# A change to a kernel

A Trainium2 kernel in raw Bass. Each change is traced through the code before it is run; then its result is given, and at the end why.

## The inputs

From the reference program:

~~~python
kernel_name = 'mk_adaln_d1_jaxref_r8_11a09c'
~~~

The reference program's inputs, by name, type and shape:

~~~text
L0_attn_x: float32 [8, 1024, 128]
L0_attn_mask: int32 [4, 256]
L0_attn_Wq: float32 [128, 128]
L0_attn_bq: float32 [128]
L0_attn_Wk: float32 [128, 128]
L0_attn_bk: float32 [128]
L0_attn_Wv: float32 [128, 128]
L0_attn_bv: float32 [128]
L0_attn_Wo: float32 [128, 128]
L0_attn_bo: float32 [128]
L0_ffn_gate_w: float32 [8, 128]
L0_ffn_lb_bias: float32 [8]
L0_ffn_expert_gate_w: float32 [8, 64, 128]
L0_ffn_expert_up_w: float32 [8, 64, 128]
L0_ffn_expert_down_w: float32 [8, 128, 64]
L0_ffn_shared_gate_w: float32 [128, 128]
L0_ffn_shared_up_w: float32 [128, 128]
L0_ffn_shared_down_w: float32 [128, 128]
L0_c: float32 [8, 128]
L0_wmod: float32 [128, 768]
~~~

## The kernel

This version passes the check below. Parts that the changes do not touch are left out, as marked.

~~~python
from contextlib import ExitStack
import concourse.bass as bass
from concourse import mybir
F32 = mybir.dt.float32
F32R = mybir.dt.float32r
BF16 = mybir.dt.bfloat16
ALU = mybir.AluOpType
ACT = mybir.ActivationFunctionType
AX_X = mybir.AxisListType.X
ts = bass.ts
P = 128
CPB = 8
HEADS, HD = 16, 8
HV = HD + 1
FV = HEADS * HV
KVW = HEADS * HD * HV
THIRDS = [(0, 6), (6, 11), (11, 16)]
UNITS = 5
MASKED_OUT = -1.0e30
LN_EPS = 1e-5
MOST = 3.0e38
ABOVE = 3.4e38
def at(b, c, lag):
    while lag > c:
        b, c = b - 1, c + CPB
    return b, c - lag, b * CPB + (c - lag)
def adaln_block(nc, x_in, wq, bq, wk, bk, wv, bv, wo, bo, gate_w, lb_bias, eg_w, eu_w, ed_w,
                sg_w, su_w, sd_w, cond, wmod, out):
    B, S, D = x_in.shape
    E, I, _ = eg_w.shape
    NCH = B * S // P
    assert D == P and S == CPB * P and E * I == (UNITS - 1) * P and D == HEADS * HD
    XCH = NCH + 2
    TILES = B * 2
    with ExitStack() as ctx:
        def sb(name, shape, dt=F32):
            return ctx.enter_context(nc.sbuf_tensor(name, shape, dt))
        def bank(name):
            return ctx.enter_context(nc.psum_tensor(name, [P, 512], F32))
        def sem(name):
            return ctx.enter_context(nc.semaphore(name))
        x_all = sb("x_all", [P, XCH * P])
# ... lines 43 to 55 left out
        ident = sb("ident", [P, P])
# ... lines 57 to 64 left out
        def ss(name, shape, dt=F32):
            return setup.enter_context(nc.sbuf_tensor(name, shape, dt))
# ... lines 67 to 74 left out
        def sr(name, shape, dt=F32):
            return router.enter_context(nc.sbuf_tensor(name, shape, dt))
# ... lines 77 to 83 left out
        def sa(name, shape, dt=F32):
            return attention.enter_context(nc.sbuf_tensor(name, shape, dt))
        w_qkv = sa("w_qkv", [P, 3 * P])
        w_o = sa("w_o", [P, P])
        w_o_ga = sa("w_o_ga", [P, P])
# ... lines 89 to 102 left out
        ones_b = sa("ones_b", [P, P], BF16)
# ... lines 104 to 109 left out
        gabo_parts = sa("gabo_parts", [P, B * D], BF16)
# ... lines 111 to 136 left out
        valT = sa("valT", [P, 2, P])
# ... lines 138 to 148 left out
        ps_q = bank("ps_q")
        ps_i = bank("ps_i")
# ... lines 151 to 172 left out
        def split_row(dve, part, row, rows, n, done, base):
            for k in range(3):
                src = row if k == 0 else rest
                nc.vector.tensor_copy(part(k), src[0:rows, 0:n]).then_inc(done, 1)
                dve.wait_ge(done, base + 2 * k + 1)
                if k < 2:
                    nc.vector.tensor_copy(hop[0:rows, 0:n], part(k)).then_inc(done, 1)
                    dve.wait_ge(done, base + 2 * k + 2)
                    nc.vector.tensor_tensor(rest[0:rows, 0:n], src[0:rows, 0:n], hop[0:rows, 0:n],
                                            ALU.subtract).then_inc(s["rest_done"], 1)
                    rest_count[0] += 1
                    dve.wait_ge(s["rest_done"], rest_count[0])
# ... lines 185 to 187 left out
        SH = UNITS - 1
        UPR = 2 * UNITS
        PARTS = (0, NCH - CPB, NCH)
        CHOICE_OPS = 14
        ROUTER_OPS = 2 * CHOICE_OPS + 9
        def unit(i):
            return (i, SH) if i < 2 else divmod(i - 2, SH)
        def pair_par(c):
            return ((c - 1) // 2 + 1) % 2 if c else 0
        def pair_cols(b, c):
            if isinstance(b, int):
                step_no = b * CPB + c
                return (0 if step_no + 2 < NCH else 2), (4 if step_no >= 6 else 2)
            return 0, 4
        def stat_before(pair):
            if isinstance(pair, int):
                return sum(2 if p < 4 or p > NCH // 2 else 4 for p in range(pair))
            return 4 * pair - 8
        def valid(n):
            return not isinstance(n, int) or 0 <= n < NCH
        def wait_count(eng, name, value, cap=None):
            if isinstance(value, int):
                if cap is not None:
                    value = min(value, cap)
                if value <= 0:
                    return
            eng.wait_ge(s[name], value)
        @block.sync
        def _(sp):
            def load(dst, src, done):
                sp.dma_start(dst, src).then_inc(done, 16)
            x_rows = x_in.rearrange("b (c p) d -> b p c d", p=P)
            out_rows = out.rearrange("b (t c p) d -> b t p c d", p=P, c=4)
            def x_batch(b):
                return x_all[:, ts(b, CPB * P)].rearrange("p (c d) -> p c d", d=D)
# ... lines 223 to 261 left out
        def _(pool):
            n = [0]
            def made(ins, wait=True):
                ins.then_inc(s["const_ident"], 1)
                n[0] += 1
                if wait:
                    pool.wait_ge(s["const_ident"], n[0])
            made(nc.gpsimd.memset(ident[:], 0.0))
            made(nc.gpsimd.affine_select(out=ident[:], in_=ident[:], compare_op=ALU.not_equal, fill=1.0,
                                         base=0, pattern=[[-1, P]], channel_multiplier=1))
            def norm_factors(pair, par, lo, hi):
                if isinstance(pair, int) and pair == 0:
                    pool.wait_ge(s["dve_const"], 2)
                pool.wait_ge(s["agg_done"], stat_before(pair) + hi - lo)
                wait_count(pool, "ln_done", pair)
                nc.gpsimd.tensor_tensor(ve[:, lo:hi], agg[:, par, lo:hi, 1], eps[:, lo:hi], ALU.add)\
                    .then_inc(s["ve_done"], 1)
                pool.wait_ge(s["ve_done"], pair + 1)
# ... lines 280 to 288 left out
            def step(b, c):
                _, c2, n2 = at(b, c, 2)
                if not isinstance(n2, int) or 0 <= n2 < NCH:
                    pool.wait_ge(s["elu_done"], n2 + 1)
                    pool.wait_ge(s["v_done"], n2 + 1)
                    if not isinstance(n2, int) or n2 >= 2:
                        pool.wait_ge(s["C_done"], 3 * n2 - 3)
                    k_b = qk[:, c2 % 4, P:2 * P].rearrange("p (h d o) -> p h d o", h=HEADS, o=1)
                    v_b = v_aug[:, c2 % 4].rearrange("p h (o m) -> p h o m", o=1)
                    shape = [P, HEADS, HD, HV]
                    nc.gpsimd.tensor_tensor(kv[:, c2 % 2, :].rearrange("p (h d m) -> p h d m", h=HEADS, d=HD),
                                            k_b.broadcast_to(shape), v_b.broadcast_to(shape),
                                            ALU.mult).then_inc(s["kv_done"], 1)
                if c % 2 == 1 and (not isinstance(b, int) or b * CPB + c - 1 <= NCH + 4):
                    lo, hi = pair_cols(b, c - 1)
                    norm_factors(b * 4 + c // 2 + 1, (c // 2 + 1) % 2, lo, hi)
                b3, c3, n = at(b, c, 3)
                if valid(n) and c3 < CPB - 1:
                    pool.wait_ge(s["s_read"], 7 * b3 + c3 + 1)
                    wait_count(pool, "inter_done", 7 * b3 + c3 - 1)
                    nc.gpsimd.tensor_tensor(s_bd[:, c3 % 2, :], s_full[:], head_mask[:], ALU.mult)\
                        .then_inc(s["sbd_done"], 1)
                b8, c8, u = at(b, c, 8)
                if valid(u):
                    pool.wait_ge(s["h2T_done"], u + 1)
                    if not isinstance(b8, int) or b8 > 0:
                        pool.wait_ge(h2_stored[c8 // 4], b8 * 32)
                    nc.gpsimd.tensor_tensor(lo_w[:, c8, :], h2T_w[:, c8 % 2, :], hi_w[:, c8, :].bitcast(F32),
                                            ALU.subtract).then_inc(s["h2w_free"], 1)
            norm_factors(0, 0, 0, 2)
            made(nc.gpsimd.tensor_copy(ident_b[:], ident[:]))
            made(nc.gpsimd.memset(tri[:], 1.0))
            made(nc.gpsimd.affine_select(out=tri[:], in_=tri[:], compare_op=ALU.is_ge, fill=0.0,
# ... lines 322 to 334 left out
            made(nc.gpsimd.iota(order[:], pattern=[[-1, E]], base=E, channel_multiplier=0,
                                allow_small_or_imprecise_dtypes=True))
            made(nc.gpsimd.memset(x_all[:, NCH * P:], 0.0))
            nc.gpsimd.memset(ones_f[:], 1.0).then_inc(s["const_all"], 1)
            for c in range(CPB):
# ... lines 340 to 342 left out
                    step(b, c)
            for c in range(CPB):
                step(B, c)
            for n in range(2):
                pool.wait_ge(s["hi_done"], n + 1)
                nc.gpsimd.tensor_tensor(hid_lo[:, n, :], hid[:, n, :], hid_hi[:, n, :].bitcast(F32),
                                        ALU.subtract).then_inc(s["lo_done"], 1)
        @block.tensor
        def _(pe):
            mm = nc.tensor.matmul
            pe.wait_ge(c_loaded, 32)
            pe.wait_ge(s["const_ident"], 2)
            nc.tensor.transpose(ps_t[:, 0:B], cond_sb[:], ident[0:B, 0:B]).then_inc(s["setup_pe"], 1)
            pe.wait_ge(s["setup_dve"], 3)
            for k in (0, 1, 3, 4, 5):
                last = mm(ps_a[:, k * B:(k + 1) * B], wmod_sb[:, ts(k, D)], condT[:, 2, :], start=True, stop=True)
            last.then_inc(s["setup_pe"], 1)
            last = mm(ps_q[0:B, 0:D], condT[:, 2, :], wmod_sb[:, ts(2, D)], start=True, stop=True)
            last.then_inc(s["setup_pe"], 1)
            pe.wait_ge(s["setup_act"], 3)
            pe.wait_ge(w_loaded, 128)
            pe.wait_ge(s["dve_const"], 1)
            pe.wait_ge(s["setup_dve"], 10)
            def step(b, c):
                _, c1, r = at(b, c, 1)
                if valid(r):
                    pe.wait_ge(s["hT_done"], r + 1)
                    wait_count(pe, "elu_done", r)
                    wait_count(pe, "v_done", r)
                    mm(ps_a[:, 0:3 * P], ones_b[:], bias_parts[:], start=True, stop=False)
                    mm(ps_a[:, 0:3 * P], hT[:, c1 % 2, :], w_qkv[:], start=False, stop=True)\
                        .then_inc(s["qkv_done"], 1)
                _, c3, q = at(b, c, 3)
                _, c5, v = at(b, c, 5)
                if valid(q):
                    pe.wait_ge(s["elu_done"], q + 1)
                if valid(q) or valid(v):
                    wait_count(pe, "qT_done", q, NCH)
                    wait_count(pe, "valT_done", v)
                if valid(q):
                    nc.tensor.transpose(ps_q[:, 0:P], qk[:, c3 % 4, 0:P], ident[:]).then_inc(s["qT_ps"], 1)
                if valid(v):
                    pe.wait_ge(s["norm_done"], v + 1)
                    nc.tensor.transpose(ps_q[:, P:2 * P], val[:, c5 % 2, :], ident[:]).then_inc(s["valT_ps"], 1)
                _, c0, a = at(b, c, 0)
                _, c8, u = at(b, c, 8)
                if valid(u):
                    pe.wait_ge(s["xn2_done"], u + 1)
                    wait_count(pe, "hT_done", a, NCH)
                    wait_count(pe, "logits_done", u)
                    nc.tensor.transpose(ps_t[:, 128:256], xn2[:, c8 % 2, :], ident[:]).then_inc(s["xn2T_ps"], 1)
                b3, c3, n = at(b, c, 3)
                if valid(n):
                    pe.wait_ge(s["kv_done"], n + 1)
                    for k, (h0, h1) in enumerate(THIRDS):
                        wait_count(pe, "qm_done", 3 * n - 2 + k)
                        w = HD * HV
                        mm(ps_c[k][:, 0:(h1 - h0) * w], tri[:], kv[:, c3 % 2, h0 * w:h1 * w],
                           start=True, stop=True).then_inc(s["C_done"], 1)
                    if c3 < CPB - 1:
                        wait_count(pe, "s_read", 7 * b3 + c3)
                        mm(ps_s[:, 0:FV], qk[:, c3 % 4, P:2 * P], v_aug[:, c3 % 4].rearrange("p h m -> p (h m)"),
                           start=(c3 == 0), stop=True, skip_group_check=True).then_inc(s["ktv_done"], 1)
                if valid(a):
                    pe.wait_ge(s["xn_done"], a + 1)
                    wait_count(pe, "hT_done", a)
                wait_count(pe, "logits_done", u)
                if valid(u):
                    pe.wait_ge(s["h2T_done"], u + 1)
                if valid(a):
                    nc.tensor.transpose(ps_t[:, 0:P], xn[:, c0 % 2, :], ident[:]).then_inc(s["xnT_done"], 1)
                if valid(u):
                    mm(ps_t[:, 256:256 + E], h2T_w[:, c8 % 2, :], rwT[:], start=True, stop=True)\
                        .then_inc(s["logits_ps"], 1)
                b5, c5, m = at(b, c, 5)
                if valid(m) or valid(n):
                    wait_count(pe, "x1_done", m)
                    wait_count(pe, "add_done", 7 * b3 + max(c3 - 1, 0), 7 * B)
                if valid(m):
                    pe.wait_ge(s["valT_done"], m + 1)
                    pe.wait_ge(s["woga_done"], b5 + 1)
                    mm(ps_i[:, 256:384], ones_b[:], gabo_parts[:, ts(b5, D)], start=True, stop=False)
                    mm(ps_i[:, 256:384], valT[:, c5 % 2, :], w_o_ga[:], start=False, stop=True)\
                        .then_inc(s["y_done"], 1)
                if valid(n) and c3 > 0:
                    pe.wait_ge(s["qT_done"], n + 1)
                    pe.wait_ge(s["sbd_done"], 7 * b3 + c3)
                    mm(ps_i[:, 0:FV], qT[:, c3 % 2, :], s_bd[:, (c3 - 1) % 2, :],
                       start=True, stop=True).then_inc(s["inter_done"], 1)
            step(0, 0)
            pe.wait_ge(w2_loaded, 128)
            nc.tensor.transpose(ps_i[:, 384:384 + E], raw_r[:], ident[0:E, 0:E])
            for bank_, shared, raw in ((ps_c[0], 0, raw_g), (ps_c[1], 1, raw_u), (ps_c[2], 2, raw_d)):
                for u in range(UNITS):
                    src = raw[:, u, :] if raw is not raw_d else raw_d[:, ts(u, P)]
                    dst = bank_[:, ts(u, P)] if u < UNITS - 1 else ps_i[:, ts(shared, P)]
                    last = nc.tensor.transpose(dst, src, ident[:])
            last.then_inc(s["setup_pe"], 1)
            step(0, 1)
            pe.wait_ge(s["const_all"], 1)
            pe.wait_ge(s["setup_dve"], 14)
            for half, bank_ in enumerate((ps_q, ps_s)):
                for b in range(4):
                    last = mm(bank_[:, ts(b, D)], spread[:, 4 * half + b, :], g8[:], start=True, stop=True)
            last.then_inc(s["setup_pe"], 1)
            step(0, 2)
            pe.wait_ge(s["setup_act"], 5)
            pe.wait_ge(s["setup_dve"], 16)
            for c in range(3, CPB):
                if c == 5:
                    pe.wait_ge(gabo_moved, 48)
                step(0, c)
            with pe.Fori(1, B) as b:
                for c in range(CPB):
                    step(b, c)
            for c in range(CPB):
                step(B, c)
            pe.wait_ge(s["qm_done"], 3 * NCH)
            pe.wait_ge(s["x1_done"], NCH)
            pe.wait_ge(s["add_done"], 7 * B)
            pe.wait_ge(s["s_read"], 7 * B)
            pe.wait_ge(s["logits_done"], NCH)
            for h in range(2):
                pe.wait_ge(h2_stored[h], 32 * (B - 1))
            def three(out_ps, w_hi, w_lo, x_hi, x_lo, start, stop):
                mm(out_ps, w_hi, x_hi, start=start, stop=False, skip_group_check=True)
                mm(out_ps, w_lo, x_hi, start=False, stop=False, skip_group_check=True)
                return mm(out_ps, w_hi, x_lo, start=False, stop=stop, skip_group_check=True)
            def gate_up(n, i, b):
                t, u = unit(i)
                j = i % 2
                tile = b * 2 + t
                x_hi = h2_hi[:, bass.ds(tile * 512, 512)]
                x_lo = h2_lo[:, bass.ds(tile * 512, 512)]
                wait_count(pe, "silu_done", n - 1)
                last = three(ps_g[j % 2][:], gw_hi[:, u, :], gw_lo[:, u, :], x_hi, x_lo, True, u == UNITS - 1)
                if u < UNITS - 1:
                    pe.wait_ge(s["selT_done"], tile + 1)
                    last = mm(ps_g[j % 2][:], pick[:, u].rearrange("e a i -> e (a i)"), selT[:, t, :],
                              start=False, stop=True, skip_group_check=True)
                last.then_inc(s["g_done"], 1)
                wait_count(pe, "hid_done", n - 1)
                three(ps_u[j % 2][:], uw_hi[:, u, :], uw_lo[:, u, :], x_hi, x_lo, True, True)\
                    .then_inc(s["u_done"], 1)
            def down(n, u, out_no, ob, j, first, last_):
                if isinstance(n, int) and n == 0:
                    pe.wait_ge(s["dwlo_done"], 1)
                pe.wait_ge(s["hi_done"], n + 1)
                if first:
                    wait_count(pe, "osb_done", out_no - 1)
                mm(ps_o[ob][:], dw_hi[:, u, :], hid_hi[:, j % 2, :], start=first, stop=False, skip_group_check=True)
                mm(ps_o[ob][:], dw_lo[:, u, :], hid_hi[:, j % 2, :], start=False, stop=False, skip_group_check=True)
                pe.wait_ge(s["lo_done"], n + 1)
                mm(ps_o[ob][:], dw_hi[:, u, :], hid_lo[:, j % 2, :], start=False, stop=last_,
                   skip_group_check=True).then_inc(s["down_done"], 1)
            def back(out_no, ob):
                pe.wait_ge(s["osb_done"], out_no + 1)
                wait_count(pe, "fin_done", out_no)
                for j in range(4):
                    last = nc.tensor.transpose(ps_x[:, ts(j, P)], o_sb[:, ob, ts(j, P)], ident[:])
                last.then_inc(s["back_done"], 1)
            def choice(no, t):
                pe.wait_ge(s["selw_done"], no + 1)
                wait_count(pe, "selT_done", no)
                for j in range(4):
                    last = nc.tensor.transpose(ps_m[:].bitcast(BF16)[0:E, ts(j, P)], sel_w[:, t, ts(j, E)], ident_b[:])
                last.then_inc(s["selT_ps"], 1)
            choice(0, 0)
# ... lines 511 to 513 left out
            def expert_row(b, first_row, last_row):
                for i in range(UPR):
                    n = b * UPR + i
                    t, u = unit(i)
                    if first_row and i == 2:
                        pe.wait_ge(s["dwhi_done"], 1)
                        pe.wait_ge(s["dwlo_done"], 2)
                    down(n, u, b * 2 + t, t, i, u == SH, u == SH - 1)
                    if i < UPR - 2:
                        gate_up(n + 2, i + 2, b)
                    elif not last_row:
                        gate_up(n + 2, i + 2 - UPR, b + 1)
                    if first_row and i == 1:
                        pe.wait_ge(s["router"], ROUTER_OPS)
                        mm(ps_m[:, 0:2 * E], ones_f[:], tot[:], start=True, stop=True).then_inc(s["tot_ps"], 1)
                    if i == 0 and not first_row:
                        back(b * 2 - 1, 1)
                    if i == 6:
                        back(b * 2, 0)
                    if u == 2 and not last_row:
                        choice(b * 2 + 2 + t, t)
            expert_row(0, True, False)
            for h in range(2):
                pe.wait_ge(h2_stored[h], 32 * B)
            with pe.Fori(1, B - 1) as b:
                expert_row(b, False, False)
            expert_row(B - 1, False, True)
            back(TILES - 1, 1)
        @block.scalar
        def _(act):
            A = nc.scalar.activation
# ... lines 545 to 547 left out
            act.wait_ge(s["setup_pe"], 2)
            A(modT[:, 0:2, :].rearrange("p k b -> p (k b)"), ps_a[:, 0:2 * B], ACT.Copy)
            A(modT[:, 3:6, :].rearrange("p k b -> p (k b)"), ps_a[:, 3 * B:6 * B], ACT.Copy)\
                .then_inc(s["setup_act"], 1)
            act.wait_ge(s["setup_pe"], 3)
            A(g_raw[:], ps_q[0:B, 0:D], ACT.Copy).then_inc(s["setup_act"], 1)
            act.wait_ge(s["setup_dve"], 4)
            def xn1(b, c):
                a_b, a_c, a = b, c, b * CPB + c
                if c == CPB:
                    a_b, a_c, a = b + 1, 0, (b + 1) * CPB
                if isinstance(a, int) and a >= NCH:
                    return
                pair = b * 4 + c // 2
                act.wait_ge(s["ln_done"], pair + 1)
                wait_count(act, "xnT_done", a - 1)
                par, col = (c // 2) % 2, c % 2
                A(xn[:, a_c % 2, :], x_all[:, ts(a, P)], ACT.Identity, bias=nmr[:, par, col:col + 1],
                  scale=rstd[:, par, col:col + 1]).then_inc(s["xn_done"], 1)
            def second_norm(b, c):
                _, c7, w = at(b, c, 7)
                if not valid(w):
                    return
                j = c7 % 2
                pair = b * 4 + (c - 1) // 2 + 1 if c else b * 4
                act.wait_ge(s["ln_done"], pair + 1)
                wait_count(act, "xn2T_ps", w - 1)
                par = pair_par(c)
                A(xn2[:, j, :], x_all[:, ts(w, P)], ACT.Identity, bias=nmr[:, par, 2 + j:3 + j],
                  scale=rstd[:, par, 2 + j:3 + j]).then_inc(s["xn2_done"], 1)
            def step(b, c):
                _, c1, r = at(b, c, 1)
                if valid(r):
                    act.wait_ge(s["qkv_done"], r + 1)
                    bk_, ck_, _ = at(b, c, 5)
                    wait_count(act, "ktv_done", 7 * bk_ + min(ck_ + 1, 7))
                    wait_count(act, "kv_done", r - 3)
                    A(v_aug[:, c1 % 4, :, 0:HD], ps_a[:, 2 * P:3 * P].rearrange("p (h m) -> p h m", m=HD),
                      ACT.Copy).then_inc(s["v_done"], 1)
                    wait_count(act, "elu_done", r - 1)
                    A(e_qk[:, c1 % 2, :], ps_a[:, 0:2 * P], ACT.Exp, bias=neg1[:]).then_inc(s["exp_done"], 1)
                _, c3, q = at(b, c, 3)
                b5, c5, v = at(b, c, 5)
                if valid(v):
                    act.wait_ge(s["valT_ps"], v + 1)
                if valid(q):
                    act.wait_ge(s["qT_ps"], q + 1)
                    wait_count(act, "inter_done", 7 * b5 + c5)
                    A(qT[:, c3 % 2, :], ps_q[:, 0:P], ACT.Copy).then_inc(s["qT_done"], 1)
                if valid(v):
                    wait_count(act, "y_done", v - 1)
                    A(valT[:, c5 % 2, :], ps_q[:, P:2 * P], ACT.Copy).then_inc(s["valT_done"], 1)
                b8, c8, u = at(b, c, 8)
                if valid(u):
                    act.wait_ge(s["xn2T_ps"], u + 1)
                    if c8 == 0:
                        A(mod2[:], modT[:, 3:5, bass.ds(b8, 1)].rearrange("p k o -> p (k o)"), ACT.Copy)\
                            .then_inc(s["mod2_done"], 1)
                        act.wait_ge(s["mod2_done"], b8 + 1)
                    if not isinstance(b8, int) or b8 > 0:
                        act.wait_ge(h2_stored[c8 // 4], b8 * 32)
                    act.wait_ge(s["h2w_free"], u + 1)
                    A(h2T_w[:, c8 % 2, :], ps_t[:, 128:256], ACT.Identity, bias=mod2[:, 0:1], scale=mod2[:, 1:2])
                    A(hi_w[:, c8, :], ps_t[:, 128:256], ACT.Identity, bias=mod2[:, 0:1],
                      scale=mod2[:, 1:2]).then_inc(s["h2T_done"], 1)
                b3, c3, n = at(b, c, 3)
                if valid(n) and c3 < CPB - 1:
                    act.wait_ge(s["ktv_done"], 7 * b3 + c3 + 1)
                    wait_count(act, "sbd_done", 7 * b3 + c3)
                    A(s_full[:], ps_s[:, 0:FV], ACT.Copy).then_inc(s["s_read"], 1)
                _, c0, a = at(b, c, 0)
                if valid(a) and c == 0:
                    A(mod1[:], modT[:, 0:2, bass.ds(b, 1)].rearrange("p k o -> p (k o)"), ACT.Copy)\
                        .then_inc(s["mod1_done"], 1)
                    act.wait_ge(s["mod1_done"], b + 1)
                if not valid(a):
                    second_norm(b, c)
                if valid(u):
                    act.wait_ge(s["logits_ps"], u + 1)
                if valid(a):
                    act.wait_ge(s["xnT_done"], a + 1)
                    wait_count(act, "qkv_done", a - 1)
                    A(hT[:, c0 % 2, :], ps_t[:, 0:P], ACT.Identity, bias=mod1[:, 0:1],
                      scale=mod1[:, 1:2]).then_inc(s["hT_done"], 1)
                if valid(u):
                    A(logits[:, ts(u, E)], ps_t[:, 256:256 + E], ACT.Copy).then_inc(s["logits_done"], 1)
                xn1(b, c + 1)
                if valid(a):
                    second_norm(b, c)
            xn1(0, 0)
            step(0, 0)
            act.wait_ge(s["setup_pe"], 4)
            for hi, bank_, k in ((gw_hi, ps_c[0], 0), (uw_hi, ps_c[1], 1)):
                A(hi[:, 0:UNITS - 1, :].rearrange("p u d -> p (u d)"), bank_[:], ACT.Copy)
                A(hi[:, UNITS - 1, :], ps_i[:, ts(k, P)], ACT.Copy)
            A(dw[:, UNITS - 1, :], ps_i[:, 2 * P:3 * P], ACT.Copy)
            A(dw_hi[:, UNITS - 1, :], ps_i[:, 2 * P:3 * P], ACT.Copy)
            A(rwT[:], ps_i[:, 384:384 + E], ACT.Copy).then_inc(s["setup_act"], 1)
            step(0, 1)
            A(dw[:, 0:UNITS - 1, :].rearrange("p u d -> p (u d)"), ps_c[2][:], ACT.Copy)
            act.wait_ge(s["setup_pe"], 5)
            A(ga_bc[:, 0:512], ps_q[:], ACT.Copy)
            A(ga_bc[:, 512:1024], ps_s[:], ACT.Copy).then_inc(s["setup_act"], 1)
            for c in range(2, CPB):
                step(0, c)
            with act.Fori(1, B) as b:
                for c in range(CPB):
                    step(b, c)
            def exp_of(part):
                act.wait_ge(s["router"], part * CHOICE_OPS + 1)
                cols = slice(PARTS[part] * E, PARTS[part + 1] * E)
                A(gl[1][:, cols], gl[0][:, cols], ACT.Exp, scale=-1.0).then_inc(s["logits_exp"], 1)
            for c in range(CPB):
                step(B, c)
                if c == 1:
                    exp_of(0)
            exp_of(1)
            A(gb_row[:], gbT[:, 0:1], ACT.Copy).then_inc(s["gbrow_done"], 1)
            def silu(n, j):
                act.wait_ge(s["g_done"], n + 1)
                wait_count(act, "hid_done", n - 1)
                A(silu_g[:, j % 2, :], ps_g[j % 2][:], ACT.Silu).then_inc(s["silu_done"], 1)
            def hidden_hi(n, j):
                act.wait_ge(s["hid_done"], n + 1)
                wait_count(act, "down_done", n - 1)
                A(hid_hi[:, j % 2, :], hid[:, j % 2, :], ACT.Copy).then_inc(s["hi_done"], 1)
            def out(out_no, ob, downs, gb):
                act.wait_ge(s["down_done"], downs)
                wait_count(act, "back_done", out_no if ob == 1 else out_no - 1)
                A(o_sb[:, ob, :], ps_o[ob][:], ACT.Identity, scale=gb)\
                    .then_inc(s["osb_done"], 1)
            def choice(no, t, reads):
                act.wait_ge(s["selT_ps"], no + 1)
                wait_count(act, "g_done", reads)
                A(selT[:, t, :], ps_m[0:E, 0:256].bitcast(BF16), ACT.Copy).then_inc(s["selT_done"], 1)
            choice(0, 0, 0)
            silu(0, 0)
            choice(1, 1, 0)
            silu(1, 1)
            def expert_row(b, first_row, last_row):
                for i in range(UPR):
                    n = b * UPR + i
                    t, u = unit(i)
                    if i == 1 and not first_row:
                        act.wait_ge(s["osb_done"], b * 2)
                    if first_row and i == 2:
                        act.wait_ge(s["wm_done"], 1)
                        A(dw_hi[:, 0:SH, :], dw[:, 0:SH, :], ACT.Copy).then_inc(s["dwhi_done"], 1)
                    hidden_hi(n, i)
                    if not (first_row and i == 0) and (i < UPR - 1 or not last_row):
                        silu(n + 1, i + 1)
                    if i == 0 and not first_row:
                        out(b * 2 - 1, 1, n, gb_row[:])
                    if i == 1 and not first_row:
                        A(gb_row[:], gbT[:, bass.ds(b, 1)], ACT.Copy).then_inc(s["gbrow_done"], 1)
                    if i == 6:
                        act.wait_ge(s["gbrow_done"], b + 1)
                        out(b * 2, 0, n, gb_row[:])
                    if u == 3 and not last_row:
                        choice(b * 2 + 2 + t, t, n + 1)
            expert_row(0, True, False)
            with act.Fori(1, B - 1) as b:
                expert_row(b, False, False)
            expert_row(B - 1, False, True)
            out(TILES - 1, 1, UPR * B, gb_row[:])
        @block.vector
        def _(dve):
            V = nc.vector
            V.memset(neg1[:], -1.0)
            V.memset(ones_b[:], 1.0)
            V.memset(v_aug[:], 1.0)
            V.memset(bias_parts[:], 0.0)
            V.memset(gabo_parts[:], 0.0).then_inc(s["dve_const"], 1)
            V.memset(minus_1[:], -1.0).then_inc(s["h2w_free"], 2)
            V.memset(eps[:], LN_EPS)
            V.memset(half_m[:], -0.5).then_inc(s["dve_const"], 1)
            def statistics(cols, chunks):
                for col, chunk in zip(cols, chunks):
                    V.bn_stats(st[:, col, :], x_all[:, chunk]).then_inc(s["stat_done"], 1)
            def mean_var(par, lo, hi):
                for col in range(lo, hi):
                    V.bn_aggr(agg[:, par, col, :], st[:, col, :]).then_inc(s["agg_done"], 1)
            def step(b, c):
                is_reg = not isinstance(b, int)
                no = b * CPB + c
                _, c1, r = at(b, c, 1)
                b3, c3, n = at(b, c, 3)
                b4, c4, v = at(b, c, 4)
                b5, c5, m = at(b, c, 5)
                if valid(r):
                    dve.wait_ge(s["exp_done"], r + 1)
                    wait_count(dve, "kv_done", r - 3)
                    wait_count(dve, "ktv_done", 7 * b5 + min(c5 + 1, 7))
                    wait_count(dve, "qT_ps", r - 3)
                    V.scalar_tensor_tensor(out=qk[:, c1 % 4, :], in0=e_qk[:, c1 % 2, :], scalar=1.0,
                                           in1=ps_a[:, 0:2 * P], op0=ALU.min, op1=ALU.max).then_inc(s["elu_done"], 1)
                def times_q(k):
                    if valid(n):
                        h0, h1 = THIRDS[k]
                        rows = (h1 - h0) * HD
                        dve.wait_ge(s["C_done"], 3 * n + k + 1)
                        V.tensor_tensor(prod[:, h0 * HD * HV:h1 * HD * HV].rearrange("p (r m) -> p r m", m=HV),
                                        ps_c[k][:, 0:rows * HV].rearrange("p (r m) -> p r m", m=HV),
                                        qk[:, c3 % 4, h0 * HD:h1 * HD].rearrange("p (r o) -> p r o", o=1)
                                        .broadcast_to([P, rows, HV]), ALU.mult).then_inc(s["qm_done"], 1)
                num = (nd if c4 > 0 else red)[:].rearrange("p (h m) -> p h m", m=HV)
                wait_count(dve, "red_done", min(n, NCH) if isinstance(n, int) else n)
                times_q(0)
                if valid(v):
                    wait_count(dve, "add_done", 7 * b4 + c4)
                    wait_count(dve, "rec_done", v)
                    V.tensor_scalar(den[:], num[:, :, HD], 1e-6, None, ALU.add).then_inc(s["den_done"], 1)
                times_q(1)
                if valid(v):
                    dve.wait_ge(s["den_done"], v + 1)
                    wait_count(dve, "norm_done", v)
                    V.reciprocal(rec[:], den[:]).then_inc(s["rec_done"], 1)
                times_q(2)
                if valid(v):
                    dve.wait_ge(s["rec_done"], v + 1)
                    wait_count(dve, "valT_ps", v - 1)
                    V.tensor_tensor(val[:, c4 % 2, :].rearrange("p (h m) -> p h m", m=HD), num[:, :, 0:HD],
                                    rec[:].rearrange("p (h o) -> p h o", o=1).broadcast_to([P, HEADS, HD]),
                                    ALU.mult).then_inc(s["norm_done"], 1)
                def attention_out():
                    if not valid(m):
                        return
                    dve.wait_ge(s["y_done"], m + 1)
                    if valid(n) and c3 > 0:
                        dve.wait_ge(s["inter_done"], 7 * b3 + c3)
                    V.tensor_tensor(x_all[:, ts(m, P)], ps_i[:, 256:384], x_all[:, ts(m, P)], ALU.add)\
                        .then_inc(s["x1_done"], 1)
                    if c5 == CPB - 1 and (is_reg or b < B):
                        V.tensor_tensor(w_o_ga[:], w_o[:], ga_bc[:, ts(b, D)], ALU.mult).then_inc(s["woga_done"], 1)
                def sum_over_d():
                    if not valid(n):
                        return
                    dve.wait_ge(s["qm_done"], 3 * n + 3)
                    if c4 == 0:
                        wait_count(dve, "norm_done", n)
                    V.tensor_reduce(red[:].rearrange("p (h m) -> p h m", m=HV),
                                    prod[:].rearrange("p (h d m) -> p h m d", d=HD, m=HV), AX_X, ALU.add)\
                        .then_inc(s["red_done"], 1)
                pairs = c % 2 == 0 and (is_reg or no <= NCH + 4)
                sum_over_d()
                attention_out()
                if pairs:
                    lo, hi = pair_cols(b, c)
                    pair = b * 4 + c // 2 + 1
                    dve.wait_ge(s["agg_done"], stat_before(pair))
                    if lo == 0:
                        statistics((0, 1), (ts(no + 2, P), ts(no + 3, P)))
                    if hi == 4:
                        dve.wait_ge(s["x1_done"], no - 4)
                        statistics((2, 3), (bass.ds(no * P - 6 * P, P), bass.ds(no * P - 5 * P, P)))
                    dve.wait_ge(s["stat_done"], stat_before(pair) + hi - lo)
                    wait_count(dve, "ln_done", pair - 1)
                if valid(n) and c3 > 0:
                    dve.wait_ge(s["red_done"], n + 1)
                    dve.wait_ge(s["inter_done"], 7 * b3 + c3)
                    V.tensor_tensor(nd[:], ps_i[:, 0:FV], red[:], ALU.add).then_inc(s["add_done"], 1)
                if pairs:
                    mean_var((c // 2 + 1) % 2, lo, hi)
            dve.wait_ge(x_loaded[0], 16)
            statistics((0, 1), (ts(0, P), ts(1, P)))
            dve.wait_ge(s["stat_done"], 2)
            mean_var(0, 0, 2)
            dve.wait_ge(s["setup_act"], 1)
            V.tensor_scalar(condT[:, 0, :], condT[:, 0, :], 1.0, None, ALU.add).then_inc(s["setup_dve"], 1)
            dve.wait_ge(s["setup_dve"], 1)
            V.reciprocal(condT[:, 1, :], condT[:, 0, :]).then_inc(s["setup_dve"], 1)
            dve.wait_ge(s["setup_dve"], 2)
            V.tensor_tensor(condT[:, 2, :], ps_t[:, 0:B], condT[:, 1, :], ALU.mult).then_inc(s["setup_dve"], 1)
            dve.wait_ge(s["setup_act"], 2)
            V.tensor_scalar(modT[:, 1, :], modT[:, 1, :], 1.0, None, ALU.add)
            V.tensor_scalar(modT[:, 4, :], modT[:, 4, :], 1.0, None, ALU.add)\
                .then_inc(s["setup_dve"], 1)
            dve.wait_ge(w_loaded, 128)
            V.tensor_scalar(bias_row[0:1, 0:2 * P], bias_row[0:1, 0:2 * P], 1.0, None, ALU.add)\
                .then_inc(s["setup_dve"], 1)
            dve.wait_ge(s["setup_dve"], 5)
            split_row(dve, lambda k: bias_parts[32 * k:32 * k + 1, 0:3 * P], bias_row, 1, 3 * P, s["setup_dve"], 5)
            for c in range(CPB):
                if c == 1:
                    dve.wait_ge(s["setup_act"], 3)
                    V.tensor_scalar(g_sgn[:], g_raw[:], 0.0, 2.0, ALU.is_ge, ALU.mult)
                    V.tensor_scalar(gb_sgn[:], modT[:, 5, :], 0.0, 2.0, ALU.is_ge, ALU.mult).then_inc(s["setup_dve"], 1)
                    dve.wait_ge(s["setup_dve"], 11)
                    V.tensor_scalar(g_sgn[:], g_sgn[:], -1.0, None, ALU.add)
                    V.tensor_scalar(gb_sgn[:], gb_sgn[:], -1.0, None, ALU.add).then_inc(s["setup_dve"], 1)
                    dve.wait_ge(s["setup_dve"], 12)
                    V.tensor_tensor(g_raw[:], g_raw[:], g_sgn[:], ALU.mult)
                    V.tensor_tensor(gbT[:], modT[:, 5, :], gb_sgn[:], ALU.mult).then_inc(s["setup_dve"], 1)
                    dve.wait_ge(s["setup_dve"], 13)
                    V.scalar_tensor_tensor(out=g8[:], in0=g_raw[:], scalar=0.25, in1=g_sgn[:], op0=ALU.max,
                                           op1=ALU.mult)
                    V.scalar_tensor_tensor(out=gbT[:], in0=gbT[:], scalar=0.25, in1=gb_sgn[:], op0=ALU.max,
                                           op1=ALU.mult).then_inc(s["setup_dve"], 1)
                if c == 2:
# ... lines 847 to 851 left out
                    for hi, lo, bank_, k in ((gw_hi, gw_lo, ps_c[0], 0), (uw_hi, uw_lo, ps_c[1], 1)):
                        V.tensor_tensor(lo[:, 0:UNITS - 1, :], bank_[:].rearrange("p (u d) -> p u d", d=P),
                                        hi[:, 0:UNITS - 1, :].bitcast(F32), ALU.subtract)
                        last = V.tensor_tensor(lo[:, UNITS - 1, :], ps_i[:, ts(k, P)],
                                               hi[:, UNITS - 1, :].bitcast(F32), ALU.subtract)
                    last.then_inc(s["setup_dve"], 1)
                if c == 3:
# ... lines 859 to 861 left out
                    dve.wait_ge(s["setup_act"], 5)
                    V.tensor_tensor(w_o_ga[:], w_o[:], ga_bc[:, 0:D], ALU.mult).then_inc(s["woga_done"], 1)
                if c == 6:
                    dve.wait_ge(x_loaded[1], 16)
# ... lines 866 to 872 left out
            def made(ins):
                ins.then_inc(s["router"], 1)
                steps[0] += 1
            def router_op(part, k):
                n0, n1 = (PARTS[part], PARTS[part + 1]) if k < CHOICE_OPS else (0, NCH)
                size = [P, n1 - n0, E]
                def g(i):
                    return gl[i][:, n0 * E:n1 * E].rearrange("p (n e) -> p n e", e=E)
                def m(i):
                    return gm[:, i, n0:n1]
                def over_e(i):
                    return m(i).rearrange("p (n o) -> p n o", o=1).broadcast_to(size)
                order_b = order[:].rearrange("p (o e) -> p o e", o=1).broadcast_to(size)
                sel = sel_m1[:, n0 * E:n1 * E]
                if k == 0:
                    dve.wait_ge(s["logits_done"], n1)
                    made(V.tensor_tensor(g(0), logits[:, n0 * E:n1 * E].rearrange("p (n e) -> p n e", e=E),
                                         lb_bc[:].rearrange("p (o e) -> p o e", o=1).broadcast_to(size), ALU.add))
                    return
                dve.wait_ge(s["router"], steps[0])
                if k == 1:
                    dve.wait_ge(s["logits_exp"], part + 1)
                    made(V.tensor_scalar(g(0), g(1), 1.0, MOST, ALU.add, ALU.min))
                if k in (2, 8):
                    made(V.tensor_reduce(m(k // 8), g(0), AX_X, ALU.min))
# ... lines 898 to 901 left out
                if k in (5, 11):
                    made(V.tensor_reduce(m(2 + k // 8), g(4), AX_X, ALU.max))
                if k in (6, 12):
                    made(V.tensor_tensor(g(2 + k // 8), g(4), over_e(2 + k // 8), ALU.is_equal))
                if k == 7:
                    made(V.scalar_tensor_tensor(out=g(0), in0=g(2), scalar=ABOVE, in1=g(0), op0=ALU.mult,
                                                op1=ALU.add))
                if k == 13:
                    made(V.scalar_tensor_tensor(out=sel.rearrange("p (n e) -> p n e", e=E), in0=g(2), scalar=-1.0,
                                                in1=g(3), op0=ALU.add, op1=ALU.add))
                if k == 14:
                    made(V.reciprocal(gm[:, 0:2, n0:n1], gm[:, 0:2, n0:n1]))
                if k == 15:
                    made(V.scalar_tensor_tensor(out=m(4), in0=m(0), scalar=1e-8, in1=m(1), op0=ALU.add, op1=ALU.add))
                if k == 16:
                    made(V.reciprocal(m(5), m(4)))
# ... lines 918 to 930 left out
            UNTIL = (1, 1, 4, 7, 11, CHOICE_OPS, CHOICE_OPS, CHOICE_OPS)
            for c in range(CPB):
# ... lines 933 to 935 left out
                if c == 5:
                    dve.wait_ge(s["router"], CHOICE_OPS)
                    for q in range(2):
                        V.tensor_copy(sel_w[:, q, :], sel_m1[:, ts(q, 4 * E)]).then_inc(s["selw_done"], 1)
            assert steps[0] == CHOICE_OPS
            def hidden(n, j):
                dve.wait_ge(s["silu_done"], n + 1)
                dve.wait_ge(s["u_done"], n + 1)
                wait_count(dve, "lo_done", n - 1)
                V.tensor_tensor(hid[:, j % 2, :], silu_g[:, j % 2, :], ps_u[j % 2][:], ALU.mult)\
                    .then_inc(s["hid_done"], 1)
            def finish(tile):
                dve.wait_ge(s["back_done"], tile + 1)
                xs = x_all[:, bass.ds(tile * 512, 512)]
                V.tensor_tensor(xs, xs, ps_x[:], ALU.add).then_inc(s["fin_done"], 1)
            def hidden_lo(n, j):
                dve.wait_ge(s["hi_done"], n + 1)
                wait_count(dve, "down_done", n - 1)
                wait_count(dve, "lo_done", n)
                V.tensor_tensor(hid_lo[:, j % 2, :], hid[:, j % 2, :], hid_hi[:, j % 2, :].bitcast(F32),
                                ALU.subtract).then_inc(s["lo_done"], 1)
# ... lines 957 to 1002 left out
_INS = ['L0_attn_x', 'L0_attn_Wq', 'L0_attn_bq', 'L0_attn_Wk', 'L0_attn_bk', 'L0_attn_Wv', 'L0_attn_bv',
# ... lines 1004 to 1006 left out
_OUTS = [((8, 1024, 128), 'float32')]
def kernel(**inputs):
# ... lines 1009 to 1014 left out
    for name in _INS:
        a = _np.ascontiguousarray(inputs[name])
        arrays[f"in_{name}_dram"] = a
        args.append(nc.dram_tensor(f"in_{name}_dram", a.shape, _mybir.dt.from_np(a.dtype), kind="ExternalInput").ap())
    for i, (shape, dtype) in enumerate(_OUTS):
        dt = _mybir.dt.from_np(_np.dtype(dtype))
        args.append(nc.dram_tensor(f"out_{i}_dram", shape, dt, kind="ExternalOutput").ap())
# ... lines 1022 to 1026 left out
~~~

## The check

Each version is built for the chip and then run in the instruction-level simulator with its race detector on. The run must end, and the outputs must be finite and agree with the reference within bounds. A version can fail by a data race, a semaphore race, a deadlock, NaN or inf, wrong values, a read of memory that it has not written, or a refusal by the build. The simulator fills memory that was never written with NaN and refuses most reads of bytes that still belong to an earlier tile.

## Change 1, to the kernel above

~~~diff
--- before.py
+++ after.py
@@ -379,6 +379,7 @@
                 if valid(q) or valid(v):
                     wait_count(pe, "qT_done", q, NCH)
                     wait_count(pe, "valT_done", v)
+                    wait_count(pe, "x1_done", v)
                 if valid(q):
                     nc.tensor.transpose(ps_q[:, 0:P], qk[:, c3 % 4, 0:P], ident[:]).then_inc(s["qT_ps"], 1)
                 if valid(v):
@@ -415,18 +416,19 @@
                     mm(ps_t[:, 256:256 + E], h2T_w[:, c8 % 2, :], rwT[:], start=True, stop=True)\
                         .then_inc(s["logits_ps"], 1)
                 b5, c5, m = at(b, c, 5)
-                if valid(m) or valid(n):
-                    wait_count(pe, "x1_done", m)
-                    wait_count(pe, "add_done", 7 * b3 + max(c3 - 1, 0), 7 * B)
                 if valid(m):
                     pe.wait_ge(s["valT_done"], m + 1)
+                    if valid(n):
+                        pe.wait_ge(s["qT_done"], n + 1)
                     pe.wait_ge(s["woga_done"], b5 + 1)
-                    mm(ps_i[:, 256:384], ones_b[:], gabo_parts[:, ts(b5, D)], start=True, stop=False)
-                    mm(ps_i[:, 256:384], valT[:, c5 % 2, :], w_o_ga[:], start=False, stop=True)\
+                    mm(ps_q[:, 256:384], ones_b[:], gabo_parts[:, ts(b5, D)], start=True, stop=False)
+                    mm(ps_q[:, 256:384], valT[:, c5 % 2, :], w_o_ga[:], start=False, stop=False)
+                    mm(ps_q[:, 256:384], ident[:], x_all[:, ts(m, P)], start=False, stop=True)\
                         .then_inc(s["y_done"], 1)
                 if valid(n) and c3 > 0:
                     pe.wait_ge(s["qT_done"], n + 1)
                     pe.wait_ge(s["sbd_done"], 7 * b3 + c3)
+                    wait_count(pe, "add_done", 7 * b3 + c3 - 1)
                     mm(ps_i[:, 0:FV], qT[:, c3 % 2, :], s_bd[:, (c3 - 1) % 2, :],
                        start=True, stop=True).then_inc(s["inter_done"], 1)
             step(0, 0)
@@ -632,6 +634,9 @@
                 if valid(u):
                     A(logits[:, ts(u, E)], ps_t[:, 256:256 + E], ACT.Copy).then_inc(s["logits_done"], 1)
                 xn1(b, c + 1)
+                if valid(v):
+                    act.wait_ge(s["y_done"], v + 1)
+                    A(x_all[:, bass.ds(b5 * (CPB * P) + c5 * P, P)], ps_q[:, 256:384], ACT.Copy).then_inc(s["x1_done"], 1)
                 if valid(a):
                     second_norm(b, c)
             xn1(0, 0)
@@ -769,15 +774,9 @@
                     V.tensor_tensor(val[:, c4 % 2, :].rearrange("p (h m) -> p h m", m=HD), num[:, :, 0:HD],
                                     rec[:].rearrange("p (h o) -> p h o", o=1).broadcast_to([P, HEADS, HD]),
                                     ALU.mult).then_inc(s["norm_done"], 1)
-                def attention_out():
-                    if not valid(m):
-                        return
-                    dve.wait_ge(s["y_done"], m + 1)
-                    if valid(n) and c3 > 0:
-                        dve.wait_ge(s["inter_done"], 7 * b3 + c3)
-                    V.tensor_tensor(x_all[:, ts(m, P)], ps_i[:, 256:384], x_all[:, ts(m, P)], ALU.add)\
-                        .then_inc(s["x1_done"], 1)
-                    if c5 == CPB - 1 and (is_reg or b < B):
+                def next_w_o_ga():
+                    if valid(m) and c5 == CPB - 1 and (is_reg or b < B):
+                        dve.wait_ge(s["y_done"], m + 1)
                         V.tensor_tensor(w_o_ga[:], w_o[:], ga_bc[:, ts(b, D)], ALU.mult).then_inc(s["woga_done"], 1)
                 def sum_over_d():
                     if not valid(n):
@@ -790,7 +789,7 @@
                         .then_inc(s["red_done"], 1)
                 pairs = c % 2 == 0 and (is_reg or no <= NCH + 4)
                 sum_over_d()
-                attention_out()
+                next_w_o_ga()
                 if pairs:
                     lo, hi = pair_cols(b, c)
                     pair = b * 4 + c // 2 + 1
~~~

### Trace

1. Hunks in order.
   - PE step, top: adds a wait `x1_done >= v` before the `ps_q` transposes.
   - PE step, bottom: drops the shared `x1_done`/`add_done` waits. y moves from `ps_i[:, 256:384]` to `ps_q[:, 256:384]`, with a third matmul `ident` x `x_all[:, ts(m, P)]`. It adds `qT_done >= n+1` before y and `add_done >= 7*b3+c3-1` before inter.
   - ACT step: after `xn1`, waits `y_done >= v+1`, copies `ps_q[:, 256:384]` into `x_all` and increments `x1_done`.
   - DVE step: `attention_out` is removed. Only the `w_o_ga` refresh stays, behind `y_done >= m+1`.

2. Operands of the new matmul. `ident` and `x_all` are F32 SBUF tensors and the slice is [128, 128]. `lhsT.T @ rhs` with the identity gives x with tokens on the partitions, which is how `valT.T @ w_o_ga` lies. The sum is (gabo + y) + x, the order of the old add. The output is 128 fp32 columns of one bank, bytes 1024 to 1536. ACT may read PSUM and write SBUF. The operands are legal and the value is right.

3. Does the accumulation survive in the shared bank? `start=True` on the first y matmul clears the whole bank's written bits. The next two have `start=False` and directly follow on the PE, with no transpose to `ps_q` between them. The transposes to columns 0:128 and 128:256 are not accumulated into, and clearing bits leaves their data. The Trainium skill's PSUM page says `first_mm` clears bits and not data, so the group is sound.

4. Collisions on `ps_q` within a step. Take step no=20: q=17, v=15. PE transposes qT(17) and valT(15). ACT waits `valT_ps >= 16` and then `qT_ps >= 18` before its first read, so both writes are over. PE writes y only after `valT_done >= 16` and `qT_done >= 18`, when both ACT reads are complete. ACT reads y after `y_done >= 16`, carried by the last of the three matmuls. No overlap.

5. Collisions across steps. At step 21, v=16, PE waits `x1_done >= 16`, which is the copy of chunk 15 in step 20. At step 5, v=0 and nothing is waited for, since no y has been issued. Step 3 or 4 has v negative and int, so `wait_count` returns. In the `Fori`, v = b*8+c-5 is at least 3. At no=NCH+4=68, v=63: q=65 is invalid, the qT wait is skipped, and no qT was transposed. The last copy gives 64, and PE waits `x1_done >= NCH` before its second phase. The setup use of `ps_q` ends at `setup_act >= 5`, waited for before step 3. Closed.

6. Is `ps_i` still guarded? It now holds only inter in the steady state, read by DVE's `nd` add. Inter for c3 is number 7*b3+c3 and waits for `add_done` 7*b3+c3-1, the preceding add. With c3=1, b3=2 it waits for 14, all of batches 0 and 1. With c3=1, b3=0 there is no predecessor. Setup reads of `ps_i` are behind `setup_act >= 5` and `setup_dve >= 16`. DVE's read waits for its own inter. The end wait `add_done >= 7*B` stays.

7. Who wrote `x_all[m]` before the PE reads it? The input DMA. The chain is DVE's `x_loaded` waits, bn_stats, `agg_done`, `ln_done`, xn, `xn_done`, and then the PE transpose of chunk m, five steps before y(m). Later batches take the same chain through the statistics; the DVE line on `x_loaded[1]` stands at c == 6, with neighbouring lines left out. The earlier readers, bn_stats and xn, are finished by that chain, so the ACT overwrite after `y_done` is ordered against them and against the PE read.

8. Who reads the new x1? DVE at even no reads chunks no-6 and no-5 after `x1_done >= no-4`: at no=20 it needs 16, ACT's step 20 copy. ACT's own `second_norm` reads chunk no-7. At odd no=21 it reads 14, waiting for the pair whose statistics DVE made at step 20 after that wait. At even no=22 it reads 15, with the same pair. So the same-engine read after write has a semaphore chain through DVE and Pool. Later, `finish` waits `back_done`, downstream of PE's `x1_done >= NCH`.

9. Can the new ACT position close a cycle? DVE at step 20 waits for ACT's step 20 copy. Before that copy ACT runs `xn1(b, c+1)`, with no=20, c=4: pair b*4+2, made by DVE in step 18. With no=21, c=5, the pair b*4+3 comes from DVE step 20, whose x1 was copied in ACT step 20. At c=7 it is pair b*4+4, from DVE at c=6. None needs a later copy. In the tail `second_norm` runs before the copy, but its pair comes from DVE step no-2 or no-1. No cycle there.

10. PE before y at step no. `norm_done >= v+1` comes from DVE step no-1 (lag 4). `kv_done >= n+1` is Pool step no-1. `xn_done` and `xn2_done` come from ACT step no-1. `h2T_done`, `qT_done` and `valT_done` sit ahead of ACT's new wait. `qm_done` at most 3n is from DVE's preceding step. ACT waits `logits_ps` and `xnT_done` ahead of the copy, and PE issues both before y. Inter follows y and needs `sbd_done` 7*b3+c3, from Pool step no-1, and the preceding add. DVE waits `inter_done` after its x1 wait, and PE inter does not need the ACT copy. Nothing circular.

11. The `w_o_ga` handover. At c5=7, DVE waits `y_done >= m+1`, so the old weights are fully read, then writes. PE's next y, c5=0, waits `woga_done >= b5+1`. Step 20 (b=2, c=4) has b5=1, c5=7 and uses `ga_bc[:, ts(2, D)]`, for batch 2. Correct.

12. Removed DVE waits. `y_done` and `inter_done` guarded only the `ps_i` read that is gone. `val` reuse has `valT_ps`, and `qk` reuse has `kv_done`, `ktv_done` and `qT_ps`. ACT's `valT` reuse has `y_done >= v-1`. None relied on the removed block.

13. Router in the tail: `exp_of(0)` after ACT step(B, 1) needs `router >= 1`. `UNTIL` puts that op in DVE's c=0 trip, and it needs 56 logits, finished at no=63. DVE step(B, 2) waits for ACT's step(B, 2) copy, which follows `exp_of(0)`, whose router op is already done. The loop body lines are left out, but either placement works.

14. Index: `b5*(CPB*P)+c5*P` equals v*128, and `b5, c5` are not reassigned in ACT's step before use. `x1_done` has one printed incrementer, ACT, in order. The bank aliases of the second phase are left out, but PE's end waits cover both changed banks.

15. Weighing: no fault found. The riskiest access is ACT's late read of `ps_q[:, 256:384]` against PE's next transposes, closed by `wait_count(pe, "x1_done", v)`. Second is the in-place x1 read by `second_norm`, closed by its `ln_done` wait. The forecast is a pass, with residual risk in the lines left out.

Verdict before the run: it passes the check (chance of passing: 86 in 100).

### Result

The version passed the check.

## Why change 1 passed

A near version failed with a data race:

~~~text
PsumBankConflict: PSUM bank conflict (core 0): DVE READ(ps_i) and the earlier Activation READ(ps_i) both use PSUM bank 3, partitions 0-31, and nothing orders them: the earlier instruction is Activation instruction #46 and engine DVE is only synchronized with Activation instructions through #42.
Prior Instruction I-2159 : ACT Activation wait:S[inter_done]>=2 out=[dt.float32@x_all_set:[[8448, 128], [1, 128]]] in=[dt.float32@ps_i_set+256:[[512, 128], [1, 128]], 0, 1, 0] func=ActivationFunctionType.Copy  update:S[x1_done]++1
[cut]
~~~

From that version to this one:

~~~diff
--- before.py
+++ after.py
@@ -380,4 +380,5 @@
                     wait_count(pe, "qT_done", q, NCH)
                     wait_count(pe, "valT_done", v)
+                    wait_count(pe, "x1_done", v)
                 if valid(q):
                     nc.tensor.transpose(ps_q[:, 0:P], qk[:, c3 % 4, 0:P], ident[:]).then_inc(s["qT_ps"], 1)
@@ -416,17 +417,17 @@
                         .then_inc(s["logits_ps"], 1)
                 b5, c5, m = at(b, c, 5)
-                if valid(m) or valid(n):
-                    wait_count(pe, "x1_done", m)
-                    wait_count(pe, "add_done", 7 * b3 + max(c3 - 1, 0), 7 * B)
                 if valid(m):
                     pe.wait_ge(s["valT_done"], m + 1)
+                    if valid(n):
+                        pe.wait_ge(s["qT_done"], n + 1)
                     pe.wait_ge(s["woga_done"], b5 + 1)
-                    mm(ps_i[:, 256:384], ones_b[:], gabo_parts[:, ts(b5, D)], start=True, stop=False)
-                    mm(ps_i[:, 256:384], valT[:, c5 % 2, :], w_o_ga[:], start=False, stop=False)
-                    mm(ps_i[:, 256:384], ident[:], x_all[:, ts(m, P)], start=False, stop=True)\
+                    mm(ps_q[:, 256:384], ones_b[:], gabo_parts[:, ts(b5, D)], start=True, stop=False)
+                    mm(ps_q[:, 256:384], valT[:, c5 % 2, :], w_o_ga[:], start=False, stop=False)
+                    mm(ps_q[:, 256:384], ident[:], x_all[:, ts(m, P)], start=False, stop=True)\
                         .then_inc(s["y_done"], 1)
                 if valid(n) and c3 > 0:
                     pe.wait_ge(s["qT_done"], n + 1)
                     pe.wait_ge(s["sbd_done"], 7 * b3 + c3)
+                    wait_count(pe, "add_done", 7 * b3 + c3 - 1)
                     mm(ps_i[:, 0:FV], qT[:, c3 % 2, :], s_bd[:, (c3 - 1) % 2, :],
                        start=True, stop=True).then_inc(s["inter_done"], 1)
@@ -636,7 +637,5 @@
                 if valid(v):
                     act.wait_ge(s["y_done"], v + 1)
-                    if valid(n) and c3 > 0:
-                        act.wait_ge(s["inter_done"], 7 * b3 + c3)
-                    A(x_all[:, ts(v, P)], ps_i[:, 256:384], ACT.Copy).then_inc(s["x1_done"], 1)
+                    A(x_all[:, bass.ds(b5 * (CPB * P) + c5 * P, P)], ps_q[:, 256:384], ACT.Copy).then_inc(s["x1_done"], 1)
                 if valid(a):
                     second_norm(b, c)
~~~

The easiest place to break this change is the bank from which ACT takes y. The passing version puts y in `ps_q[:, 256:384]`. After setup, ACT is the only printed reader of `ps_q` in the steps, and PE the only writer. PE issues y after `valT_done >= m + 1` and `qT_done >= n + 1`, so ACT's two earlier reads are complete. ACT copies after `y_done >= v + 1`. PE's next transposes wait in `wait_count(pe, "x1_done", v)`.

The near version kept y in `ps_i[:, 256:384]`. Its message names ACT's Copy, with `wait:S[inter_done]>=2` and `x1_done` as update, against a DVE read of `ps_i` in bank 3. The wait value 2 fits m=0, n=2, step 5. The DVE instruction is likely the `nd` add of that step. Both reads waited for inter, but neither waited for the other, and at odd c DVE has no `x1_done` wait.

The passing kernel before the change did both `ps_i` reads on DVE, so they were never on two engines. Now `ps_i` keeps only inter, read by DVE and guarded by `wait_count(pe, "add_done", 7 * b3 + c3 - 1)`. The deciding rule is in the message, and the Trainium skill's PSUM page agrees that a ScalarE read and a VectorE read of one bank and quadrant collide.

The trace in hindsight. The forecast was right, by the right cause. Steps 4, 5 and 6 decided it: ACT alone reads y's bank, each handover has a wait, and `ps_i` is left with DVE as its reader.

One step is false. Step 12 says the removed DVE waits "guarded only the ps_i read that is gone". The old `y_done >= m + 1` also kept the `w_o_ga` rewrite behind PE's read of the old weights; `next_w_o_ga` retains it, as step 11 found.

Step 6 (what `setup_dve >= 16` covers), step 7 (input loading), step 13 (router placement) and step 14 (second-phase banks) rested partly on left-out lines. The pass settles those doubts for the simulator only; a chip run is not run.

To carry over. When the reading of a PSUM result moves to another engine, list every reader of that whole bank, not only of those columns, and check that a wait orders the new read against each access by another engine, reads included.
